# A change to a kernel

A Trainium2 kernel in raw Bass. Each change is traced through the code before it is run; then its result is given, and at the end why.

## The inputs

The reference program's inputs, by name, type and shape:

~~~text
L0_attn_hidden_states: float32 [8, 512, 128]
L0_attn_Wq: float32 [128, 1024]
L0_attn_Wk: float32 [128, 1024]
L0_attn_Wv: float32 [128, 1024]
L0_attn_Wo: float32 [1024, 128]
L0_attn_rel_bias: float32 [32, 16]
L0_ffn_Wg: float32 [8, 128]
L0_ffn_W1: float32 [8, 352, 128]
L0_ffn_W2: float32 [8, 352, 128]
L0_ffn_W3: float32 [8, 128, 352]
L0_c: float32 [8, 128]
L0_wmod: float32 [128, 768]
~~~

## The kernel

This version passes the check below. Parts that the changes do not touch are left out, as marked.

~~~python
from contextlib import ExitStack
import numpy as np
import concourse.bass as bass
from concourse import mybir
F32 = mybir.dt.float32
F32R = mybir.dt.float32r
BF16 = mybir.dt.bfloat16
ALU = mybir.AluOpType
ACT = mybir.ActivationFunctionType
P = 128
B, S, D = 8, 512, 128
H, DK = 16, 64
NP = H // 2
NT = S // P
NBUCKET, MAX_DIST = 32, 128
SAT = 91
BANDW = P + 2 * (SAT - 1)
T1W = S + (NT - 1) * P
NE, HF = 8, 352
EPS = 1e-5
HCH = [(0, 128), (128, 128), (256, 96)]
def bucket(rp):
# ... lines 23 to 47 left out
NLINE = N1 + N2
def raw(ap):
    return ap.bitcast(F32)
def band(kt):
    lo = max(0, kt * P - (SAT - 1))
    hi = min(S, kt * P + P + SAT - 1)
    return lo, hi, lo - (kt * P - (SAT - 1))
def build(nc, x, wq, wk, wv, wo, rel_bias, wg, w1, w2, w3, cT, wmod, onehot, pick, ident, flip,
          out):
    x1_dram = nc.dram_tensor("x1_dram", [B, S, D], F32, kind="Internal").ap()
    line_dram = nc.dram_tensor("line_dram", [H, NLINE], F32, kind="Internal").ap()
    line_bf_dram = nc.dram_tensor("line_bf_dram", [H, N1], BF16, kind="Internal").ap()
    far_dram = nc.dram_tensor("far_dram", [H, 2 * NT, S], F32, kind="Internal").ap()
    with ExitStack() as whole:
        def keep(name, shape, dt=F32):
            return whole.enter_context(nc.sbuf_tensor(name, shape, dt))
        g_attn = keep("g_attn", [P, B, D])
        g_ffn = keep("g_ffn", [P, B, D])
        modT = keep("modT", [P, 6, B])
        stats2 = keep("stats2", [P, B * NT, 6])
        eye = keep("eye", [P, P])
        ps = whole.enter_context(nc.psum_tensor("ps", [P, 8, 512], F32))
# ... lines 70 to 72 left out
def attention(nc, ps, x, wq, wk, wv, wo, rel_bias, cT, wmod, onehot, pick, ident, flip,
              x1_dram, line_dram, line_bf_dram, far_dram, g_attn, g_ffn, modT, stats2, eye):
    with ExitStack() as ctx:
        def sb(name, shape, dt=F32):
            return ctx.enter_context(nc.sbuf_tensor(name, shape, dt))
        def sem(name):
            return ctx.enter_context(nc.semaphore(name))
# ... lines 80 to 88 left out
        h_hi = sb("h_hi", [P, S], F32R)
        h_lo = sb("h_lo", [P, S], F32R)
        h_tmp = sb("h_tmp", [P, S])
# ... lines 92 to 108 left out
        xn = sb("xn", [P, NT, D])
# ... lines 110 to 112 left out
        rstd = sb("rstd", [P, B * NT])
        nmr = sb("nmr", [P, B * NT])
# ... lines 115 to 131 left out
        in_x = sem("in_x"); in_w = sem("in_w"); in_s = sem("in_s"); in_wo = sem("in_wo")
# ... lines 133 to 139 left out
        LINES_BF, FAR_DONE, C_REP, CLEARED = 1, 2, 3, 7
        counted = []
        def stream_sem(name, per_batch):
            s = sem(name)
            counted.append((s, per_batch))
            return s
        x_landed = stream_sem("x_landed", 16)
        xn_ready = stream_sem("xn_ready", 1)
        xt_done = stream_sem("xt_done", 1)
# ... lines 149 to 169 left out
        p_ready = stream_sem("p_ready", 4 * NP)
# ... lines 171 to 185 left out
        ST, MX = ps[:, 0:4, :], ps[:, 4:6, :]
        PV, MISC = ps[:, 6, :], ps[:, 7, :]
        MROWS = DK + NT
        def rows(h):
            return slice(DK * h, DK * h + DK)
        def others(h):
            return slice(DK * (1 - h), DK * (1 - h) + DK)
        def at(b, per_batch, c):
            return (b + 1) * per_batch + c
        FIRST, ROUND, LAST = range(0, 2), [(0, p) for p in range(2, NP)] + [(1, 0), (1, 1)], range(2, NP)
        with nc.Block() as block:
            lowered_lines = [(a, min(a + 512, NLINE + NT * S)) for a in range(0, NLINE + NT * S, 512)]
            NL = len(lowered_lines)
# ... lines 199 to 236 left out
            def _(pool):
                for s, n in counted:
                    pool.sem_inc(s, n)
                nc.gpsimd.memset(minus_ones[:, :], -1.0).then_inc(p_pool, 1)
                nc.gpsimd.memset(row_max[:, :, :], 0.0)
                for i in range(3):
                    nc.gpsimd.memset(small[:, 5 + i, :], EPS if i == 0 else 0.0).then_inc(p_pool, 1)
# ... lines 244 to 246 left out
                def step(ins):
                    n[0] += 1
                    ins.then_inc(d_chain, 1)
                    dve.wait_ge(d_chain, n[0])
# ... lines 251 to 317 left out
            def _(pe):
                pe.wait_ge(in_s, 80)
                for i, (a, e) in enumerate(lowered_lines):
                    if i >= 8:
                        pe.wait_ge(p_act, i - 7)
                    nc.tensor.matmul(ps[0:H, i % 8, 0:e - a], bias_w, onehot_sb[:, a:e],
                                     start=True, stop=True).then_inc(p_pe, 1)
                pe.wait_ge(p_dve, C_REP)
                pe.wait_ge(p_act, NL)
                for j in range(6):
                    ins = nc.tensor.matmul(ps[:, 4, j * B:(j + 1) * B], wmod_sb[:, j * D:(j + 1) * D],
                                           small[:, 4, :], start=True, stop=True)
                ins.then_inc(p_pe, 1)
                for j in range(2):
                    gate = wmod_sb[:, (2 + 3 * j) * D:(3 + 3 * j) * D]
                    for b in range(B):
                        rep = (x_in if b < 4 else x_res)[:, b % 4, :]
                        ins = nc.tensor.matmul(ps[:, 2 * j + b // 4, (b % 4) * D:(b % 4 + 1) * D],
                                               rep, gate, start=True, stop=True)
                ins.then_inc(p_pe, 1)
                pe.wait_ge(flip_bf_ready, 1)
                pe.wait_ge(in_band, 32)
                for n in range(2 * H):
                    if n >= 2:
                        pe.wait_ge(qk_done, n - 1)
                    half = n % 2 * (T1W // 2)
                    nc.tensor.matmul(ps[:, 6 + n % 2, 0:T1W // 2], flip_bf,
                                     bias_qk[:, n // 2, half:half + T1W // 2],
                                     start=True, stop=True).then_inc(qk_flip, 1)
                pe.wait_ge(mod_read, 1)
                for h in range(H):
                    if h >= 2:
                        pe.wait_ge(kq_done, h - 1)
                    nc.tensor.matmul(ps[:, 4 + h % 2, 0:BANDW], flip_sb, bias_kq[:, h, :],
                                     start=True, stop=True).then_inc(kq_flip, 1)
            @block.scalar
            def _(act):
                for i, (a, e) in enumerate(lowered_lines):
                    act.wait_ge(p_pe, i + 1)
                    nc.scalar.activation(lines[:, a:e], ps[0:H, i % 8, 0:e - a], ACT.Copy).then_inc(p_act, 1)
                act.wait_ge(p_act, NL)
                nc.scalar.activation(far_hi, lines[:, NLINE:], ACT.Copy).then_inc(p_act, 1)
                act.wait_ge(in_s, 80)
                nc.scalar.activation(small[:, 1, :], small[:, 0, :], ACT.Exp, scale=-1.0).then_inc(p_act, 1)
                act.wait_ge(stats_ready, 1)
                act.wait_ge(p_pool, 4)
                nc.scalar.activation(nmr[:, :], mean_var[:, :, 1], ACT.Sqrt,
                                     bias=small[:, 5, 0:1]).then_inc(p_act, 1)
                act.wait_ge(in_w, 48)
                for i, hi in enumerate((wqk_h[:, 0, :], wqk_h[:, 1, :], wv_h[:, :])):
                    nc.scalar.activation(hi, w_raw[:, i * H * DK:(i + 1) * H * DK], ACT.Copy).then_inc(p_act, 1)
                for n in range(2 * H):
                    act.wait_ge(qk_flip, n + 1)
                    nc.scalar.activation(
                        bias_qk[:, n // 2, n % 2 * T1W // 2:(n % 2 + 1) * T1W // 2],
                        ps[:, 6 + n % 2, 0:T1W // 2], ACT.Copy).then_inc(qk_done, 1)
        with nc.Block() as block:
# ... lines 375 to 408 left out
                def slot(b, p):
                    place_pair(b, p + 2)
# ... lines 411 to 435 left out
            def _(pool):
                def slot(b, p, outputs=True, scores=True):
                    for h in range(2 if scores else 0):
                        n = 2 * p + h
                        pr = probs[:, p % 2, h]
                        pool.wait_ge(p_ready, at(b, 4 * NP, 4 * p + 2 * h + 2))
                        pool.wait_ge(keys_summed, at(b, H, n))
                        nc.gpsimd.tensor_tensor(
                            half_sum[:, :], pr[:, 0:2, :].rearrange("p t s -> p (t s)"),
                            pr[:, 2:4, :].rearrange("p t s -> p (t s)"), ALU.add).then_inc(half_ready, 1)
                        pool.wait_ge(half_ready, at(b, H, n + 1))
                        pool.wait_ge(sum_mm, at(b, NP, p))
                        nc.gpsimd.tensor_tensor(key_sum[:, h, :], half_sum[:, 0:S], half_sum[:, S:],
                                                ALU.add).then_inc(keys_summed, 1)
                for p in FIRST:
                    slot(0, p)
                with pool.Fori(0, B - 1) as b:
                    for nb, p in ROUND:
                        slot(b + nb, p)
                for p in LAST:
                    slot(B - 1, p)
# ... lines 457 to 459 left out
                def high_tokens(b):
                    act.wait_ge(h_tmp_ready, at(b, 1, 1))
                    act.wait_ge(kq_mm, at(b, 2 * NP, 0))
                    nc.scalar.activation(h_hi[:, :], h_tmp[:, :], ACT.Copy).then_inc(h_hi_ready, 1)
# ... lines 464 to 475 left out
                def high_queries(b, p):
                    act.wait_ge(kq_mm, at(b, 2 * NP, 2 * p + 2))
                    nc.scalar.activation(q_hi[:, :], MISC, ACT.Copy, scale=0.5).then_inc(q_hi_ready, 1)
# ... lines 479 to 541 left out
                def normalise(b):
                    dve.wait_ge(x_landed, at(b, 16, 16))
                    dve.wait_ge(xt_done, at(b, 1, 0))
                    for t in range(NT):
                        at_t = bass.ds(b * NT + t, 1)
                        ins = nc.vector.tensor_scalar(xn[:, t, :], x_in[:, t, :], rstd[:, at_t],
                                                      nmr[:, at_t], ALU.mult, ALU.add)
                    ins.then_inc(xn_ready, 1)
                def modulate(b):
                    dve.wait_ge(xt_done, at(b, 1, 1))
                    dve.wait_ge(h_lo_ready, at(b, 1, 0))
                    dve.wait_ge(h_hi_ready, at(b, 1, 0))
                    nc.vector.tensor_scalar(h_tmp[:, :], MISC, modT[:, 1, bass.ds(b, 1)],
                                            modT[:, 0, bass.ds(b, 1)], ALU.mult, ALU.add).then_inc(h_tmp_ready, 1)
                def low_tokens(b):
                    dve.wait_ge(h_hi_ready, at(b, 1, 1))
                    dve.wait_ge(kq_mm, at(b, 2 * NP, 0))
                    nc.vector.tensor_tensor(h_lo[:, :], h_tmp[:, :], h_hi[:, :].bitcast(F32),
                                            ALU.subtract).then_inc(h_lo_ready, 1)
# ... lines 561 to 675 left out
            def _(pe):
                def transpose_tokens(b):
                    pe.wait_ge(xn_ready, at(b, 1, 1))
                    pe.wait_ge(q_lo_ready, at(b, NP, 0))
                    for t in range(NT):
                        ins = nc.tensor.transpose(MISC[:, t * P:(t + 1) * P], xn[:, t, :], eye[:, :])
                    ins.then_inc(xt_done, 1)
# ... lines 683 to 700 left out
                def project_queries(b, p):
                    pe.wait_ge(k_lo_ready, at(b, NP, p + 1))
                    project(p, 1)
# ... lines 704 to 717 left out
                def maxima_scores(b, p, tiles):
                    for i in tiles:
# ... lines 720 to 727 left out
                        nc.tensor.matmul(MX[:, i % 2, :], qa[:, p % 2, h, t * P:(t + 1) * P],
                                         kab[:, p % 2, h, 0, :], start=True, stop=True).then_inc(mx_mm, 1)
                def scores_a(b, p, u):
                    h, kt0 = u // 2, 2 * (u % 2)
                    pe.wait_ge(p_ready, at(b, 4 * NP, 4 * p + u - 1))
                    for kt in (kt0, kt0 + 1):
                        nc.tensor.matmul(ST[:, kt, :], kab[:, p % 2, h, 0, kt * P:(kt + 1) * P],
                                         qa[:, p % 2, h, :], start=True, stop=False)
# ... lines 736 to 744 left out
                def scores(b, p, u):
                    scores_a(b, p, u)
                    scores_b(b, p, u)
                def weighted_values(b, p, kt):
                    if kt == 0:
                        pe.wait_ge(p_ready, at(b, 4 * NP, 4 * (p + 1)))
                        pe.wait_ge(o_ready, at(b, NP, p))
                    for h in range(2):
# ... lines 753 to 755 left out
                    if kt == NT - 1:
                        ins.then_inc(pv_mm, 1)
                def denominators(b, p, following=True):
                    pe.wait_ge(keys_summed, at(b, H, 2 * (p + 1)))
                    pe.wait_ge(q_lo_ready, at(b, NP, p + 3 if following else NP))
                    if p == 5 and following:
                        pe.wait_ge(h_tmp_ready, at(b, 1, 2))
# ... lines 763 to 768 left out
                def output_projection(b):
# ... lines 770 to 774 left out
                    ins.then_inc(wo_mm, 1)
                def slot(b, p, outputs=True, ahead=True, project=True, prior=True, following=True):
                    transpose_maxima(b, p)
                    if p == 6 and project:
# ... lines 779 to 832 left out
def experts(nc, ps, wg, w1, w2, w3, x1_dram, g_ffn, modT, stats2, eye, out):
    with ExitStack() as ctx:
        def sb(name, shape, dt=F32):
            return ctx.enter_context(nc.sbuf_tensor(name, shape, dt))
        def sem(name):
            return ctx.enter_context(nc.semaphore(name))
        NC = len(HCH)
        w12_raw = sb("w12_raw", [P, 2, NE * HF])
        w12_h = sb("w12_h", [P, 2, NE * HF], F32R)
        w12_l = sb("w12_l", [P, 2, NE * HF], F32R)
        w3_sb = sb("w3_sb", [P, NC, NE, D])
        wg_sb = sb("wg_sb", [P, NE])
        mv = sb("mv", [P, B * NT, 2])
        rstd = sb("rstd2", [P, B * NT])
        nmr = sb("nmr2", [P, B * NT])
        eps = sb("eps2", [P, 1])
        iota = sb("iota", [P, NE])
        x1 = sb("x1", [P, NT, D])
        xn = sb("xn2", [P, NT, D])
        h_hi = sb("h2_hi", [P, S], F32R)
        h_lo = sb("h2_lo", [P, S], F32R)
        h_tmp = sb("h2_tmp", [P, S])
# ... lines 855 to 858 left out
        weight = sb("weight", [P, NT, NE])
        weight2 = sb("weight2", [P, NT, NE])
        act_g = sb("act_g", [P, 2, S])
        hidden = sb("hidden", [P, 2, NC, S])
        acc = sb("acc", [P, 2, NT, D])
        y_out = sb("y_out", [P, NT, D])
        in_w = sem("f_in_w"); in_x = sem("f_in_x"); chain = sem("f_chain")
        chain_seen = sem("f_chain_seen")
        v_ready = sem("f_v_ready"); r_ready = sem("f_r_ready"); p_ready = sem("f_pool")
        wh = sem("f_wh"); wl = sem("f_wl")
        xn_ready = sem("f_xn"); xt_done = sem("f_xt"); hi_ready = sem("f_hi")
        tmp_ready = sem("f_tmp"); lo_ready = sem("f_lo"); gate_mm = sem("f_gate_mm")
        g_mm = sem("f_g_mm"); u_mm = sem("f_u_mm"); silu_ready = sem("f_silu"); hid_ready = sem("f_hid")
        y_mm = sem("f_y_mm"); y_added = sem("f_y_added"); out_ready = sem("f_out"); stored = sem("f_stored")
        NU = NE * NC
        with nc.Block() as block:
            @block.sync
            def _(sp):
                sp.dma_start(wg_sb[:, :], wg).then_inc(in_w, 16)
                for c, (r0, n) in enumerate(HCH):
                    sp.dma_start(w3_sb[0:n, c, :, :], w3[r0:r0 + n]).then_inc(in_w, 16)
                for i, w in enumerate((w1, w2)):
                    sp.dma_start(w12_raw[:, i, :], w).then_inc(in_w, 16)
                with sp.Fori(0, B) as b:
                    sp.wait_ge(out_ready, b)
                    sp.dma_start(x1[:, :, :], x1_dram[bass.ds(b, 1)].rearrange("o (t p) d -> p (o t) d", p=P)
                                 ).then_inc(in_x, 16)
                    sp.wait_ge(out_ready, b + 1)
                    sp.dma_start(out[bass.ds(b, 1)].rearrange("o (t p) d -> p (o t) d", p=P), y_out[:, :, :]
                                 ).then_inc(stored, 16)
                sp.wait_ge(stored, 16 * B)
            @block.gpsimd
            def _(pool):
                nc.gpsimd.memset(eps[:, :], EPS).then_inc(p_ready, 1)
                for e in range(NE):
                    nc.gpsimd.memset(iota[:, e:e + 1], float(e)).then_inc(p_ready, 1)
            @block.scalar
            def _(act):
                act.wait_ge(v_ready, 1)
                act.wait_ge(p_ready, 1)
                nc.scalar.activation(nmr[:, :], mv[:, :, 1], ACT.Sqrt, bias=eps[:, 0:1]).then_inc(r_ready, 1)
                act.wait_ge(in_w, 96)
                for i in range(2):
                    nc.scalar.activation(w12_h[:, i, :], w12_raw[:, i, :], ACT.Copy).then_inc(wh, 1)
                with act.Fori(0, B) as b:
                    act.wait_ge(xt_done, b + 1)
                    act.wait_ge(u_mm, b * NU)
                    nc.scalar.activation(h_hi[:, :], ps[:, 6, :], ACT.Identity, scale=modT[:, 4, bass.ds(b, 1)],
                                         bias=modT[:, 3, bass.ds(b, 1)]).then_inc(hi_ready, 1)
                    for i in range(NU):
                        n = HCH[i % NC][1]
                        act.wait_ge(g_mm, b * NU + i + 1)
                        act.wait_ge(hid_ready, b * NU + max(i - 1, 0))
                        nc.scalar.activation(act_g[0:n, i % 2, :], ps[0:n, 2 * (i % 2), :], ACT.Silu
                                             ).then_inc(silu_ready, 1)
            @block.vector
            def _(dve):
                for t in range(B * NT):
                    ins = nc.vector.bn_aggr(mv[:, t, :], stats2[:, t, :])
                ins.then_inc(v_ready, 1)
                dve.wait_ge(r_ready, 1)
                nc.vector.reciprocal(rstd[:, :], nmr[:, :]).then_inc(chain, 1)
                dve.wait_ge(chain, 1)
                nc.vector.scalar_tensor_tensor(out=nmr[:, :], in0=mv[:, :, 1], scalar=EPS, in1=rstd[:, :],
                                               op0=ALU.add, op1=ALU.mult).then_inc(chain, 1)
                dve.wait_ge(chain, 2)
                nc.vector.scalar_tensor_tensor(out=nmr[:, :], in0=nmr[:, :], scalar=-0.5, in1=rstd[:, :],
                                               op0=ALU.mult, op1=ALU.mult).then_inc(chain, 1)
                dve.wait_ge(chain, 3)
                nc.vector.scalar_tensor_tensor(out=rstd[:, :], in0=nmr[:, :], scalar=1.5, in1=rstd[:, :],
                                               op0=ALU.add, op1=ALU.mult).then_inc(chain, 1)
                dve.wait_ge(chain, 4)
                nc.vector.scalar_tensor_tensor(out=nmr[:, :], in0=mv[:, :, 0], scalar=-1.0, in1=rstd[:, :],
                                               op0=ALU.mult, op1=ALU.mult).then_inc(chain, 1)
                dve.wait_ge(chain, 5)
                for i in range(2):
                    dve.wait_ge(wh, i + 1)
                    nc.vector.tensor_tensor(w12_l[:, i, :], w12_raw[:, i, :], w12_h[:, i, :].bitcast(F32),
                                            ALU.subtract).then_inc(wl, 1)
                dve.wait_ge(p_ready, 1 + NE)
                PER = 7
                with dve.Fori(0, B) as b:
                    n = [0]
                    def step(ins):
                        n[0] += 1
                        ins.then_inc(chain, 1)
                        dve.wait_ge(chain, b * PER + 5 + n[0]).then_inc(chain_seen, 1)
                    dve.wait_ge(in_x, b * 16 + 16)
                    dve.wait_ge(xt_done, b)
                    for t in range(NT):
                        ins = nc.vector.tensor_scalar(xn[:, t, :], x1[:, t, :], rstd[:, bass.ds(b * NT + t, 1)],
                                                      nmr[:, bass.ds(b * NT + t, 1)], ALU.mult, ALU.add)
                    ins.then_inc(xn_ready, 1)
                    dve.wait_ge(xt_done, b + 1)
                    dve.wait_ge(gate_mm, b)
                    nc.vector.tensor_scalar(h_tmp[:, :], ps[:, 7, :], modT[:, 4, bass.ds(b, 1)],
                                            modT[:, 3, bass.ds(b, 1)], ALU.mult, ALU.add).then_inc(tmp_ready, 1)
                    dve.wait_ge(tmp_ready, b + 1)
                    dve.wait_ge(hi_ready, b + 1)
                    dve.wait_ge(u_mm, b * NU)
                    nc.vector.tensor_tensor(h_lo[:, :], h_tmp[:, :], h_hi[:, :].bitcast(F32),
                                            ALU.subtract).then_inc(lo_ready, 1)
                    dve.wait_ge(gate_mm, b + 1)
                    step(nc.vector.tensor_copy(score[:, :, :].rearrange("p t e -> p (t e)"), ps[:, 6, 0:NT * NE]))
# ... lines 963 to 969 left out
                    for t in range(NT):
                        for k, w in enumerate((weight, weight2)):
# ... lines 972 to 974 left out
                    step(nc.vector.tensor_tensor(weight[:, :, :], weight[:, :, :], weight2[:, :, :], ALU.add))
                    def add_expert(e):
                        dve.wait_ge(y_mm, b * NE + e + 1)
                        for t in range(NT):
                            y = ps[:, 4 + e % 2, t * D:(t + 1) * D]
                            if e == 0:
                                ins = nc.vector.tensor_scalar(acc[:, 0, t, :], y, weight[:, t, 0:1], None, ALU.mult)
                            else:
                                ins = nc.vector.scalar_tensor_tensor(
                                    out=acc[:, e % 2, t, :], in0=y, scalar=weight[:, t, e:e + 1],
                                    in1=acc[:, (e - 1) % 2, t, :], op0=ALU.mult, op1=ALU.add)
                        ins.then_inc(y_added, 1)
                        dve.wait_ge(y_added, b * NE + e + 1)
                    for i in range(NU):
                        e, c = i // NC, i % NC
                        rows = HCH[c][1]
                        dve.wait_ge(silu_ready, b * NU + i + 1)
                        dve.wait_ge(u_mm, b * NU + i + 1)
                        dve.wait_ge(y_mm, b * NE + max(e - 1, 0))
                        nc.vector.tensor_tensor(hidden[0:rows, e % 2, c, :], ps[0:rows, 2 * (i % 2) + 1, :],
                                                act_g[0:rows, i % 2, :], ALU.mult).then_inc(hid_ready, 1)
                        if c == NC - 1 and e:
                            add_expert(e - 1)
                    add_expert(NE - 1)
                    dve.wait_ge(stored, b * 16)
                    gate = g_ffn[:, bass.ds(b, 1), :].to_broadcast([P, NT, D])
                    step(nc.vector.tensor_tensor(acc[:, 0, :, :], acc[:, 1, :, :], gate, ALU.mult))
                    nc.vector.tensor_tensor(y_out[:, :, :], acc[:, 0, :, :], x1[:, :, :], ALU.add).then_inc(out_ready, 1)
            @block.tensor
            def _(pe):
                pe.wait_ge(in_w, 96)
                pe.wait_ge(wl, 2)
                with pe.Fori(0, B) as b:
                    pe.wait_ge(xn_ready, b + 1)
                    for copy in range(2):
                        for t in range(NT):
                            ins = nc.tensor.transpose(ps[:, 6 + copy, t * P:(t + 1) * P], xn[:, t, :], eye[:, :])
                    ins.then_inc(xt_done, 1)
                    pe.wait_ge(lo_ready, b + 1)
                    pe.wait_ge(hi_ready, b + 1)
                    for t in range(NT):
                        ins = nc.tensor.matmul(ps[:, 6, t * NE:(t + 1) * NE], h_tmp[:, t * P:(t + 1) * P], wg_sb[:, :],
                                               start=True, stop=True)
                    ins.then_inc(gate_mm, 1)
                    def down(e):
                        pe.wait_ge(hid_ready, b * NU + NC * (e + 1))
                        pe.wait_ge(y_added, b * NE + max(e - 1, 0))
                        for t in range(NT):
                            for c, (r0, n) in enumerate(HCH):
                                ins = nc.tensor.matmul(ps[:, 4 + e % 2, t * D:(t + 1) * D],
                                                       hidden[0:n, e % 2, c, t * P:(t + 1) * P], w3_sb[0:n, c, e, :],
                                                       start=c == 0, stop=c == NC - 1)
                        ins.then_inc(y_mm, 1)
                    for i in range(NU):
                        e, c = i // NC, i % NC
                        r0, n = HCH[c]
                        pe.wait_ge(hid_ready, b * NU + max(i - 1, 0))
                        for k, s in enumerate((g_mm, u_mm)):
                            dst = ps[0:n, 2 * (i % 2) + k, :]
                            col = slice(e * HF + r0, e * HF + r0 + n)
                            nc.tensor.matmul(dst, w12_h[:, k, col], h_hi[:, :], start=True, stop=False)
                            nc.tensor.matmul(dst, w12_h[:, k, col], h_lo[:, :], start=False, stop=False)
                            nc.tensor.matmul(dst, w12_l[:, k, col], h_hi[:, :], start=False, stop=True).then_inc(s, 1)
                        if c == 0 and e:
                            down(e - 1)
                    down(NE - 1)
def kernel(L0_attn_hidden_states, L0_attn_Wq, L0_attn_Wk, L0_attn_Wv, L0_attn_Wo, L0_attn_rel_bias,
           L0_ffn_Wg, L0_ffn_W1, L0_ffn_W2, L0_ffn_W3, L0_c, L0_wmod):
    import concourse.bacc as bacc
    from concourse.bass_utils import run_bass_kernel_spmd
    def flat(w):
        return np.ascontiguousarray(np.asarray(w).transpose(2, 0, 1).reshape(D, NE * HF))
    arrays = {
        "x": L0_attn_hidden_states, "wq": L0_attn_Wq, "wk": L0_attn_Wk, "wv": L0_attn_Wv, "wo": L0_attn_Wo,
        "rel_bias": L0_attn_rel_bias, "wg": np.asarray(L0_ffn_Wg).T,
        "w1": flat(L0_ffn_W1), "w2": flat(L0_ffn_W2), "w3": np.asarray(L0_ffn_W3).transpose(2, 0, 1),
        "cT": np.asarray(L0_c).T, "wmod": L0_wmod, **shape_constants(),
    }
    arrays = {k: np.ascontiguousarray(a) for k, a in arrays.items()}
    nc = bacc.Bacc("TRN2", target_bir_lowering=False, num_devices=1, dynamic_dma_scratch_size=1024)
    args = {k: nc.dram_tensor(k, a.shape, mybir.dt.from_np(a.dtype), kind="ExternalInput").ap()
            for k, a in arrays.items()}
    out = nc.dram_tensor("out", [B, S, D], F32, kind="ExternalOutput").ap()
    build(nc, **args, out=out)
    return run_bass_kernel_spmd(nc, [arrays], core_ids=[0]).results[0]["out"]
~~~

## The check

Each version is built for the chip and then run in the instruction-level simulator with its race detector on. The run must end, and the outputs must be finite and agree with the reference within bounds. A version can fail by a data race, a semaphore race, a deadlock, NaN or inf, wrong values, a read of memory that it has not written, or a refusal by the build. The simulator fills memory that was never written with NaN and refuses most reads of bytes that still belong to an earlier tile.

## Change 1, to the kernel above

~~~diff
--- before.py
+++ after.py
@@ -837,6 +837,9 @@
         def sem(name):
             return ctx.enter_context(nc.semaphore(name))
         NC = len(HCH)
+        NU = NE * NC
+        NSLICE = 4
+        SL = NE * HF // NSLICE
         w12_raw = sb("w12_raw", [P, 2, NE * HF])
         w12_h = sb("w12_h", [P, 2, NE * HF], F32R)
         w12_l = sb("w12_l", [P, 2, NE * HF], F32R)
@@ -847,118 +850,160 @@
         nmr = sb("nmr2", [P, B * NT])
         eps = sb("eps2", [P, 1])
         iota = sb("iota", [P, NE])
-        x1 = sb("x1", [P, NT, D])
+        x1 = sb("x1", [P, 2, NT, D])
         xn = sb("xn2", [P, NT, D])
-        h_hi = sb("h2_hi", [P, S], F32R)
-        h_lo = sb("h2_lo", [P, S], F32R)
+        h_hi = sb("h2_hi", [P, 2, S], F32R)
+        h_lo = sb("h2_lo", [P, 2, S], F32R)
         h_tmp = sb("h2_tmp", [P, S])
         score = sb("score", [P, NT, NE])
         best = sb("best", [P, NT, 8])
         best_at = sb("best_at", [P, NT, 8], mybir.dt.uint32)
         best_f = sb("best_f", [P, NT, 2])
-        weight = sb("weight", [P, NT, NE])
+        weight1 = sb("weight1", [P, NT, NE])
         weight2 = sb("weight2", [P, NT, NE])
+        weight = sb("weight", [P, 2, NT, NE])
         act_g = sb("act_g", [P, 2, S])
         hidden = sb("hidden", [P, 2, NC, S])
         acc = sb("acc", [P, 2, NT, D])
+        gated = sb("gated", [P, NT, D])
         y_out = sb("y_out", [P, NT, D])
-        in_w = sem("f_in_w"); in_x = sem("f_in_x"); chain = sem("f_chain")
+        in_w12 = sem("f_in_w12"); in_w3 = sem("f_in_w3"); in_wg = sem("f_in_wg")
+        v_ready = sem("f_v_ready"); r_ready = sem("f_r_ready"); consts = sem("f_consts")
+        w_hi = sem("f_w_hi"); w_lo = sem("f_w_lo")
+        chain = sem("f_chain")
         chain_seen = sem("f_chain_seen")
-        v_ready = sem("f_v_ready"); r_ready = sem("f_r_ready"); p_ready = sem("f_pool")
-        wh = sem("f_wh"); wl = sem("f_wl")
-        xn_ready = sem("f_xn"); xt_done = sem("f_xt"); hi_ready = sem("f_hi")
-        tmp_ready = sem("f_tmp"); lo_ready = sem("f_lo"); gate_mm = sem("f_gate_mm")
-        g_mm = sem("f_g_mm"); u_mm = sem("f_u_mm"); silu_ready = sem("f_silu"); hid_ready = sem("f_hid")
-        y_mm = sem("f_y_mm"); y_added = sem("f_y_added"); out_ready = sem("f_out"); stored = sem("f_stored")
-        NU = NE * NC
+        counted = []
+        def stream_sem(name, per_batch):
+            s = sem(name)
+            counted.append((s, per_batch))
+            return s
+        x1_landed = stream_sem("f_x1_landed", 16)
+        xn_ready = stream_sem("f_xn_ready", 1)
+        xt_done = stream_sem("f_xt_done", 1)
+        tmp_ready = stream_sem("f_tmp_ready", 1)
+        hi_ready = stream_sem("f_hi_ready", 1)
+        lo_ready = stream_sem("f_lo_ready", 1)
+        gate_mm = stream_sem("f_gate_mm", 1)
+        score_read = stream_sem("f_score_read", 1)
+        g_mm = stream_sem("f_g_mm", NU)
+        u_mm = stream_sem("f_u_mm", NU)
+        silu_ready = stream_sem("f_silu_ready", NU)
+        hid_ready = stream_sem("f_hid_ready", NU)
+        y_mm = stream_sem("f_y_mm", NE)
+        y_added = stream_sem("f_y_added", NE)
+        gated_ready = stream_sem("f_gated_ready", 1)
+        out_ready = stream_sem("f_out_ready", 1)
+        stored = stream_sem("f_stored", 16)
+        def at(b, per_batch, c):
+            return (b + 1) * per_batch + c
+        X_AT, T_AT, MOD_AT, LOW_AT, GATE_AT, TOP_AT = 3, 6, 7, 9, 12, 13
+        def rounds(engine, one_round):
+            with engine.Fori(0, B // 2) as i:
+                for par in range(2):
+                    one_round(i, 2 * i + par, par)
         with nc.Block() as block:
             @block.sync
             def _(sp):
-                sp.dma_start(wg_sb[:, :], wg).then_inc(in_w, 16)
+                def load_x1(b, par, source):
+                    sp.wait_ge(out_ready, at(b, 1, -1))
+                    sp.dma_start(x1[:, par, :, :],
+                                 x1_dram[bass.ds(source, 1)].rearrange("o (t p) d -> p (o t) d", p=P)
+                                 ).then_inc(x1_landed, 16)
+                load_x1(0, 0, 0)
+                for j in range(NSLICE):
+                    for i, w in enumerate((w1, w2)):
+                        sp.dma_start(w12_raw[:, i, j * SL:(j + 1) * SL], w[:, j * SL:(j + 1) * SL]
+                                     ).then_inc(in_w12, 16)
+                    if j == 0:
+                        sp.dma_start(wg_sb[:, :], wg).then_inc(in_wg, 16)
                 for c, (r0, n) in enumerate(HCH):
-                    sp.dma_start(w3_sb[0:n, c, :, :], w3[r0:r0 + n]).then_inc(in_w, 16)
-                for i, w in enumerate((w1, w2)):
-                    sp.dma_start(w12_raw[:, i, :], w).then_inc(in_w, 16)
-                with sp.Fori(0, B) as b:
-                    sp.wait_ge(out_ready, b)
-                    sp.dma_start(x1[:, :, :], x1_dram[bass.ds(b, 1)].rearrange("o (t p) d -> p (o t) d", p=P)
-                                 ).then_inc(in_x, 16)
-                    sp.wait_ge(out_ready, b + 1)
+                    sp.dma_start(w3_sb[0:n, c, :, :], w3[r0:r0 + n]).then_inc(in_w3, 16)
+                def one_round(i, b, par):
+                    load_x1(b + 1, 1 - par, (b + 1) % B)
+                    sp.wait_ge(out_ready, at(b, 1, 1))
                     sp.dma_start(out[bass.ds(b, 1)].rearrange("o (t p) d -> p (o t) d", p=P), y_out[:, :, :]
                                  ).then_inc(stored, 16)
-                sp.wait_ge(stored, 16 * B)
+                rounds(sp, one_round)
+                sp.wait_ge(stored, at(B, 16, 0))
+                sp.wait_ge(x1_landed, at(B, 16, 16))
             @block.gpsimd
             def _(pool):
-                nc.gpsimd.memset(eps[:, :], EPS).then_inc(p_ready, 1)
+                for s, n in counted:
+                    pool.sem_inc(s, n)
+                nc.gpsimd.memset(eps[:, :], EPS).then_inc(consts, 1)
                 for e in range(NE):
-                    nc.gpsimd.memset(iota[:, e:e + 1], float(e)).then_inc(p_ready, 1)
+                    nc.gpsimd.memset(iota[:, e:e + 1], float(e)).then_inc(consts, 1)
             @block.scalar
             def _(act):
                 act.wait_ge(v_ready, 1)
-                act.wait_ge(p_ready, 1)
+                act.wait_ge(consts, 1)
                 nc.scalar.activation(nmr[:, :], mv[:, :, 1], ACT.Sqrt, bias=eps[:, 0:1]).then_inc(r_ready, 1)
-                act.wait_ge(in_w, 96)
-                for i in range(2):
-                    nc.scalar.activation(w12_h[:, i, :], w12_raw[:, i, :], ACT.Copy).then_inc(wh, 1)
-                with act.Fori(0, B) as b:
-                    act.wait_ge(xt_done, b + 1)
-                    act.wait_ge(u_mm, b * NU)
-                    nc.scalar.activation(h_hi[:, :], ps[:, 6, :], ACT.Identity, scale=modT[:, 4, bass.ds(b, 1)],
-                                         bias=modT[:, 3, bass.ds(b, 1)]).then_inc(hi_ready, 1)
-                    for i in range(NU):
-                        n = HCH[i % NC][1]
-                        act.wait_ge(g_mm, b * NU + i + 1)
-                        act.wait_ge(hid_ready, b * NU + max(i - 1, 0))
-                        nc.scalar.activation(act_g[0:n, i % 2, :], ps[0:n, 2 * (i % 2), :], ACT.Silu
-                                             ).then_inc(silu_ready, 1)
+                def high_tokens(b, par):
+                    act.wait_ge(tmp_ready, at(b, 1, 1))
+                    act.wait_ge(u_mm, at(b, NU, 1 - NU))
+                    nc.scalar.activation(h_hi[:, par, :], h_tmp[:, :], ACT.Copy).then_inc(hi_ready, 1)
+                def silu(b, i):
+                    n = HCH[i % NC][1]
+                    act.wait_ge(g_mm, at(b, NU, i + 1))
+                    act.wait_ge(hid_ready, at(b, NU, i - 1))
+                    nc.scalar.activation(act_g[0:n, i % 2, :], ps[0:n, 2 * (i % 2), :], ACT.Silu
+                                         ).then_inc(silu_ready, 1)
+                for j in range(NSLICE):
+                    act.wait_ge(in_w12, 32 * (j + 1))
+                    nc.scalar.activation(w12_h[:, :, j * SL:(j + 1) * SL], w12_raw[:, :, j * SL:(j + 1) * SL],
+                                         ACT.Copy).then_inc(w_hi, 1)
+                    if j == 0:
+                        high_tokens(0, 0)
+                silu(0, 0)
+                def one_round(i, b, par):
+                    for u in range(1, NU):
+                        silu(b, u)
+                        if u == MOD_AT:
+                            high_tokens(b + 1, 1 - par)
+                    silu(b + 1, 0)
+                rounds(act, one_round)
             @block.vector
             def _(dve):
+                steps = [0]
+                SETUP, PER = 5 + 5, 5
+                turn = [None]
+                def step(ins):
+                    steps[0] += 1
+                    done = steps[0] if turn[0] is None else SETUP + turn[0] * 2 * PER + steps[0]
+                    ins.then_inc(chain, 1)
+                    dve.wait_ge(chain, done).then_inc(chain_seen, 1)
                 for t in range(B * NT):
                     ins = nc.vector.bn_aggr(mv[:, t, :], stats2[:, t, :])
                 ins.then_inc(v_ready, 1)
                 dve.wait_ge(r_ready, 1)
-                nc.vector.reciprocal(rstd[:, :], nmr[:, :]).then_inc(chain, 1)
-                dve.wait_ge(chain, 1)
-                nc.vector.scalar_tensor_tensor(out=nmr[:, :], in0=mv[:, :, 1], scalar=EPS, in1=rstd[:, :],
-                                               op0=ALU.add, op1=ALU.mult).then_inc(chain, 1)
-                dve.wait_ge(chain, 2)
-                nc.vector.scalar_tensor_tensor(out=nmr[:, :], in0=nmr[:, :], scalar=-0.5, in1=rstd[:, :],
-                                               op0=ALU.mult, op1=ALU.mult).then_inc(chain, 1)
-                dve.wait_ge(chain, 3)
-                nc.vector.scalar_tensor_tensor(out=rstd[:, :], in0=nmr[:, :], scalar=1.5, in1=rstd[:, :],
-                                               op0=ALU.add, op1=ALU.mult).then_inc(chain, 1)
-                dve.wait_ge(chain, 4)
-                nc.vector.scalar_tensor_tensor(out=nmr[:, :], in0=mv[:, :, 0], scalar=-1.0, in1=rstd[:, :],
-                                               op0=ALU.mult, op1=ALU.mult).then_inc(chain, 1)
-                dve.wait_ge(chain, 5)
-                for i in range(2):
-                    dve.wait_ge(wh, i + 1)
-                    nc.vector.tensor_tensor(w12_l[:, i, :], w12_raw[:, i, :], w12_h[:, i, :].bitcast(F32),
-                                            ALU.subtract).then_inc(wl, 1)
-                dve.wait_ge(p_ready, 1 + NE)
-                PER = 7
-                with dve.Fori(0, B) as b:
-                    n = [0]
-                    def step(ins):
-                        n[0] += 1
-                        ins.then_inc(chain, 1)
-                        dve.wait_ge(chain, b * PER + 5 + n[0]).then_inc(chain_seen, 1)
-                    dve.wait_ge(in_x, b * 16 + 16)
-                    dve.wait_ge(xt_done, b)
-                    for t in range(NT):
-                        ins = nc.vector.tensor_scalar(xn[:, t, :], x1[:, t, :], rstd[:, bass.ds(b * NT + t, 1)],
-                                                      nmr[:, bass.ds(b * NT + t, 1)], ALU.mult, ALU.add)
+                step(nc.vector.reciprocal(rstd[:, :], nmr[:, :]))
+                step(nc.vector.scalar_tensor_tensor(out=nmr[:, :], in0=mv[:, :, 1], scalar=EPS, in1=rstd[:, :],
+                                                    op0=ALU.add, op1=ALU.mult))
+                step(nc.vector.scalar_tensor_tensor(out=nmr[:, :], in0=nmr[:, :], scalar=-0.5, in1=rstd[:, :],
+                                                    op0=ALU.mult, op1=ALU.mult))
+                step(nc.vector.scalar_tensor_tensor(out=rstd[:, :], in0=nmr[:, :], scalar=1.5, in1=rstd[:, :],
+                                                    op0=ALU.add, op1=ALU.mult))
+                step(nc.vector.scalar_tensor_tensor(out=nmr[:, :], in0=mv[:, :, 0], scalar=-1.0, in1=rstd[:, :],
+                                                    op0=ALU.mult, op1=ALU.mult))
+                def normalise(b, par, source):
+                    dve.wait_ge(x1_landed, at(b, 16, 16))
+                    dve.wait_ge(xt_done, at(b, 1, 0))
+                    for t in range(NT):
+                        at_t = bass.ds(source * NT + t, 1)
+                        ins = nc.vector.tensor_scalar(xn[:, t, :], x1[:, par, t, :], rstd[:, at_t],
+                                                      nmr[:, at_t], ALU.mult, ALU.add)
                     ins.then_inc(xn_ready, 1)
-                    dve.wait_ge(xt_done, b + 1)
-                    dve.wait_ge(gate_mm, b)
-                    nc.vector.tensor_scalar(h_tmp[:, :], ps[:, 7, :], modT[:, 4, bass.ds(b, 1)],
-                                            modT[:, 3, bass.ds(b, 1)], ALU.mult, ALU.add).then_inc(tmp_ready, 1)
-                    dve.wait_ge(tmp_ready, b + 1)
-                    dve.wait_ge(hi_ready, b + 1)
-                    dve.wait_ge(u_mm, b * NU)
-                    nc.vector.tensor_tensor(h_lo[:, :], h_tmp[:, :], h_hi[:, :].bitcast(F32),
+                def modulate(b, source):
+                    dve.wait_ge(xt_done, at(b, 1, 1))
+                    dve.wait_ge(gate_mm, at(b, 1, 0))
+                    nc.vector.tensor_scalar(h_tmp[:, :], ps[:, 7, :], modT[:, 4, bass.ds(source, 1)],
+                                            modT[:, 3, bass.ds(source, 1)], ALU.mult, ALU.add).then_inc(tmp_ready, 1)
+                def low_tokens(b, par):
+                    dve.wait_ge(hi_ready, at(b, 1, 1))
+                    nc.vector.tensor_tensor(h_lo[:, par, :], h_tmp[:, :], h_hi[:, par, :].bitcast(F32),
                                             ALU.subtract).then_inc(lo_ready, 1)
-                    dve.wait_ge(gate_mm, b + 1)
+                def top_two(b, par):
+                    dve.wait_ge(gate_mm, at(b, 1, 1))
                     step(nc.vector.tensor_copy(score[:, :, :].rearrange("p t e -> p (t e)"), ps[:, 6, 0:NT * NE]))
                     for t in range(NT):
                         ins = nc.vector.max(best[:, t, :], score[:, t, :])
@@ -968,76 +1013,128 @@
                     step(ins)
                     step(nc.vector.tensor_copy(best_f[:, :, :], best_at[:, :, 0:2]))
                     for t in range(NT):
-                        for k, w in enumerate((weight, weight2)):
+                        for k, w in enumerate((weight1, weight2)):
                             ins = nc.vector.tensor_scalar(w[:, t, :], iota[:, :], best_f[:, t, k:k + 1],
                                                           best[:, t, k:k + 1], ALU.is_equal, ALU.mult)
                     step(ins)
-                    step(nc.vector.tensor_tensor(weight[:, :, :], weight[:, :, :], weight2[:, :, :], ALU.add))
-                    def add_expert(e):
-                        dve.wait_ge(y_mm, b * NE + e + 1)
-                        for t in range(NT):
-                            y = ps[:, 4 + e % 2, t * D:(t + 1) * D]
-                            if e == 0:
-                                ins = nc.vector.tensor_scalar(acc[:, 0, t, :], y, weight[:, t, 0:1], None, ALU.mult)
-                            else:
-                                ins = nc.vector.scalar_tensor_tensor(
-                                    out=acc[:, e % 2, t, :], in0=y, scalar=weight[:, t, e:e + 1],
-                                    in1=acc[:, (e - 1) % 2, t, :], op0=ALU.mult, op1=ALU.add)
-                        ins.then_inc(y_added, 1)
-                        dve.wait_ge(y_added, b * NE + e + 1)
-                    for i in range(NU):
-                        e, c = i // NC, i % NC
-                        rows = HCH[c][1]
-                        dve.wait_ge(silu_ready, b * NU + i + 1)
-                        dve.wait_ge(u_mm, b * NU + i + 1)
-                        dve.wait_ge(y_mm, b * NE + max(e - 1, 0))
-                        nc.vector.tensor_tensor(hidden[0:rows, e % 2, c, :], ps[0:rows, 2 * (i % 2) + 1, :],
-                                                act_g[0:rows, i % 2, :], ALU.mult).then_inc(hid_ready, 1)
-                        if c == NC - 1 and e:
-                            add_expert(e - 1)
-                    add_expert(NE - 1)
-                    dve.wait_ge(stored, b * 16)
+                    nc.vector.tensor_tensor(weight[:, par, :, :], weight1[:, :, :], weight2[:, :, :],
+                                            ALU.add).then_inc(score_read, 1)
+                def hide(b, i):
+                    e, c = i // NC, i % NC
+                    n = HCH[c][1]
+                    dve.wait_ge(silu_ready, at(b, NU, i + 1))
+                    dve.wait_ge(u_mm, at(b, NU, i + 1))
+                    dve.wait_ge(y_mm, at(b, NE, e - 1))
+                    nc.vector.tensor_tensor(hidden[0:n, e % 2, c, :], ps[0:n, 2 * (i % 2) + 1, :],
+                                            act_g[0:n, i % 2, :], ALU.mult).then_inc(hid_ready, 1)
+                def add_expert(b, par, e):
+                    dve.wait_ge(y_mm, at(b, NE, e + 1))
+                    dve.wait_ge(y_added, at(b, NE, e))
+                    for t in range(NT):
+                        y = ps[:, 4 + e % 2, t * D:(t + 1) * D]
+                        if e == 0:
+                            ins = nc.vector.tensor_scalar(acc[:, 0, t, :], y, weight[:, par, t, 0:1], None, ALU.mult)
+                        else:
+                            ins = nc.vector.scalar_tensor_tensor(
+                                out=acc[:, e % 2, t, :], in0=y, scalar=weight[:, par, t, e:e + 1],
+                                in1=acc[:, (e - 1) % 2, t, :], op0=ALU.mult, op1=ALU.add)
+                    ins.then_inc(y_added, 1)
+                def output(b, par):
                     gate = g_ffn[:, bass.ds(b, 1), :].to_broadcast([P, NT, D])
-                    step(nc.vector.tensor_tensor(acc[:, 0, :, :], acc[:, 1, :, :], gate, ALU.mult))
-                    nc.vector.tensor_tensor(y_out[:, :, :], acc[:, 0, :, :], x1[:, :, :], ALU.add).then_inc(out_ready, 1)
+                    dve.wait_ge(y_added, at(b, NE, NE))
+                    nc.vector.tensor_tensor(gated[:, :, :], acc[:, 1, :, :], gate, ALU.mult).then_inc(gated_ready, 1)
+                    dve.wait_ge(gated_ready, at(b, 1, 1))
+                    dve.wait_ge(stored, at(b, 16, 0))
+                    nc.vector.tensor_tensor(y_out[:, :, :], gated[:, :, :], x1[:, par, :, :], ALU.add
+                                            ).then_inc(out_ready, 1)
+                def low_weights(j):
+                    dve.wait_ge(w_hi, j + 1)
+                    cols = slice(j * SL, (j + 1) * SL)
+                    nc.vector.tensor_tensor(w12_l[:, :, cols], w12_raw[:, :, cols],
+                                            w12_h[:, :, cols].bitcast(F32), ALU.subtract).then_inc(w_lo, 1)
+                normalise(0, 0, 0)
+                modulate(0, 0)
+                low_weights(0)
+                low_tokens(0, 0)
+                dve.wait_ge(consts, 1 + NE)
+                for j in range(1, NSLICE):
+                    low_weights(j)
+                top_two(0, 0)
+                hide(0, 0)
+                def one_round(i, b, par):
+                    if par == 0:
+                        turn[0], steps[0] = i, 0
+                    following = (b + 1) % B
+                    for u in range(1, NU + 1):
+                        hide(b, u)
+                        if u == X_AT:
+                            normalise(b + 1, 1 - par, following)
+                        if u == MOD_AT:
+                            modulate(b + 1, following)
+                        if u == LOW_AT:
+                            low_tokens(b + 1, 1 - par)
+                        if u == TOP_AT:
+                            top_two(b + 1, 1 - par)
+                        if u % NC == 2 and u > NC:
+                            add_expert(b, par, u // NC - 1)
+                    add_expert(b, par, NE - 1)
+                    output(b, par)
+                rounds(dve, one_round)
             @block.tensor
             def _(pe):
-                pe.wait_ge(in_w, 96)
-                pe.wait_ge(wl, 2)
-                with pe.Fori(0, B) as b:
-                    pe.wait_ge(xn_ready, b + 1)
-                    for copy in range(2):
-                        for t in range(NT):
-                            ins = nc.tensor.transpose(ps[:, 6 + copy, t * P:(t + 1) * P], xn[:, t, :], eye[:, :])
+                def transpose_tokens(b):
+                    pe.wait_ge(xn_ready, at(b, 1, 1))
+                    pe.wait_ge(tmp_ready, at(b, 1, 0))
+                    for t in range(NT):
+                        ins = nc.tensor.transpose(ps[:, 7, t * P:(t + 1) * P], xn[:, t, :], eye[:, :])
                     ins.then_inc(xt_done, 1)
-                    pe.wait_ge(lo_ready, b + 1)
-                    pe.wait_ge(hi_ready, b + 1)
+                def gate_scores(b):
+                    pe.wait_ge(tmp_ready, at(b, 1, 1))
+                    pe.wait_ge(score_read, at(b, 1, 0))
                     for t in range(NT):
                         ins = nc.tensor.matmul(ps[:, 6, t * NE:(t + 1) * NE], h_tmp[:, t * P:(t + 1) * P], wg_sb[:, :],
                                                start=True, stop=True)
                     ins.then_inc(gate_mm, 1)
-                    def down(e):
-                        pe.wait_ge(hid_ready, b * NU + NC * (e + 1))
-                        pe.wait_ge(y_added, b * NE + max(e - 1, 0))
-                        for t in range(NT):
-                            for c, (r0, n) in enumerate(HCH):
-                                ins = nc.tensor.matmul(ps[:, 4 + e % 2, t * D:(t + 1) * D],
-                                                       hidden[0:n, e % 2, c, t * P:(t + 1) * P], w3_sb[0:n, c, e, :],
-                                                       start=c == 0, stop=c == NC - 1)
-                        ins.then_inc(y_mm, 1)
-                    for i in range(NU):
-                        e, c = i // NC, i % NC
-                        r0, n = HCH[c]
-                        pe.wait_ge(hid_ready, b * NU + max(i - 1, 0))
-                        for k, s in enumerate((g_mm, u_mm)):
-                            dst = ps[0:n, 2 * (i % 2) + k, :]
-                            col = slice(e * HF + r0, e * HF + r0 + n)
-                            nc.tensor.matmul(dst, w12_h[:, k, col], h_hi[:, :], start=True, stop=False)
-                            nc.tensor.matmul(dst, w12_h[:, k, col], h_lo[:, :], start=False, stop=False)
-                            nc.tensor.matmul(dst, w12_l[:, k, col], h_hi[:, :], start=False, stop=True).then_inc(s, 1)
-                        if c == 0 and e:
-                            down(e - 1)
-                    down(NE - 1)
+                def chunk(b, par, i):
+                    e, c = i // NC, i % NC
+                    r0, n = HCH[c]
+                    pe.wait_ge(hid_ready, at(b, NU, i - 1))
+                    for k, s in enumerate((g_mm, u_mm)):
+                        dst = ps[0:n, 2 * (i % 2) + k, :]
+                        col = slice(e * HF + r0, e * HF + r0 + n)
+                        nc.tensor.matmul(dst, w12_h[:, k, col], h_hi[:, par, :], start=True, stop=False)
+                        nc.tensor.matmul(dst, w12_h[:, k, col], h_lo[:, par, :], start=False, stop=False)
+                        nc.tensor.matmul(dst, w12_l[:, k, col], h_hi[:, par, :], start=False, stop=True).then_inc(s, 1)
+                def down(b, e):
+                    pe.wait_ge(hid_ready, at(b, NU, NC * (e + 1)))
+                    pe.wait_ge(y_added, at(b, NE, e - 1))
+                    for t in range(NT):
+                        for c, (r0, n) in enumerate(HCH):
+                            ins = nc.tensor.matmul(ps[:, 4 + e % 2, t * D:(t + 1) * D],
+                                                   hidden[0:n, e % 2, c, t * P:(t + 1) * P], w3_sb[0:n, c, e, :],
+                                                   start=c == 0, stop=c == NC - 1)
+                    ins.then_inc(y_mm, 1)
+                transpose_tokens(0)
+                pe.wait_ge(in_wg, 16)
+                gate_scores(0)
+                pe.wait_ge(lo_ready, at(0, 1, 1))
+                pe.wait_ge(w_lo, 1)
+                chunk(0, 0, 0)
+                pe.wait_ge(w_lo, NSLICE)
+                pe.wait_ge(in_w3, 16 * NC)
+                def one_round(i, b, par):
+                    for u in range(1, NU):
+                        if u == T_AT:
+                            transpose_tokens(b + 1)
+                        if u == GATE_AT:
+                            gate_scores(b + 1)
+                        chunk(b, par, u)
+                        if u % NC == 0:
+                            down(b, u // NC - 1)
+                    pe.wait_ge(lo_ready, at(b, 1, 2))
+                    chunk(b + 1, 1 - par, 0)
+                    down(b, NE - 1)
+                rounds(pe, one_round)
 def kernel(L0_attn_hidden_states, L0_attn_Wq, L0_attn_Wk, L0_attn_Wv, L0_attn_Wo, L0_attn_rel_bias,
            L0_ffn_Wg, L0_ffn_W1, L0_ffn_W2, L0_ffn_W3, L0_c, L0_wmod):
     import concourse.bacc as bacc
~~~

### Trace

1. Hunks in order.
- Declarations: `NU`, `NSLICE = 4`, `SL = 704`. `x1`, `h_hi`, `h_lo` and `weight` get two slots; `weight1` and `gated` are new. `in_w` splits into `in_w12`, `in_w3`, `in_wg`; 17 semaphores enter `counted`; `at`, the position constants and `rounds` are added.
- SP: `load_x1(0, 0, 0)` first, eight sliced w1/w2 loads with wg after the first two, three w3 loads, then a prefetch of x1 in each round.
- Pool: `sem_inc` of each counted semaphore, then the constants.
- ACT: weights copied by slice; `h_hi` now comes from `h_tmp`; silu runs one unit ahead.
- DVE: normalise, modulate, low_tokens and top_two for b+1 inside round b.
- Second DVE hunk: weight slots, `hide`, `add_expert`, `output`, the new schedule.
- PE: one transpose set in bank 7, gate in bank 6, chunks in banks 0-3, down in banks 4-5.

2. Space. Large rows per partition: weights 3 x 22528, w3 12288, hidden 12288, x1/h_hi/h_lo/act_g/acc 4096 each, xn/h_tmp/gated/y_out 2048 each. The total is near 118 KiB with the smaller ones; adding the outer gates of 8 KiB stays far below about 208 KiB.

3. Chunk pipeline. `chunk(0, 0, 0)` waits `hid_ready >= 23`, which pool's 24 meets. Chunk i waits 24 + i - 1, so hide i-2, the last reader of its two banks, is done. At the turn, `chunk(b + 1, ..., 0)` waits at(b+1,24,-1), so hide 22 of b is done. Chunk 22 used the same banks 0 and 1. `silu` uses the same count for `act_g`. Banks 0-3 close.

4. Does the last expert deadlock? `hide(b, 24)` needs silu(b+1,0) and chunk(b+1,0). PE reaches that chunk after chunk 23 and `lo_ready >= b+3`, supplied by pool plus the b+2 calls of low_tokens through batch b+1, the last at u=9. `hide(b,24)` also needs y_mm at(b,8,7), given by down(b,6) at PE u=21. Then down(b,7) needs hides 0-23. No cycle. It writes bank 5 and waits for six added experts, so expert 5 is out of that bank. At the next batch down 0 waits at(b+1,8,-1), so expert 6 is out of bank 4.

5. Prefetched tokens. DVE normalises b+1 after hide 3, PE transposes before chunk 6, and modulate follows hide 7 with `xt_done` at(b+1,1,1). Bank 7 is rewritten only after `tmp_ready`. `h_tmp` is rewritten after `gate_mm` at(b+1,1,0); low_tokens of b has waited `hi_ready`, so ACT's read is done too. `h_hi[1-par]` waits u_mm at(b+1,24,-23): chunk 0 of b has completed, and PE matmuls complete in order, so every read by b-1 is over. `h_lo` inherits this through `hi_ready`. Bank 6 waits `score_read`. PE gate at u=12 precedes DVE top_two after hide 13. These close.

6. Is `weight` read before it has landed on DVE? top_two's write of `weight` increments only `score_read`, and DVE does not wait on it. A following `hide` increments `hid_ready` after it, PE's down waits for that, and `add_expert` waits `y_mm`. DVE is a strict FIFO whose next held operation starts after the pipe drains, and the route through PE puts a semaphore wait between the write and the read. `acc` is closed by `dve.wait_ge(y_added, at(b, NE, e))`, and `gated` by `gated_ready`.

7. Chain count. Setup has 5 steps. top_two has score copy, best, best_at, best_f and weight1/2, five if the unseen lines are as `PER = 7` implied (7 minus the two removed steps). `SETUP` = 10 includes top_two(0). Turn i adds 10, and `steps` restarts only at par 0. Turn 0 waits 11 to 20; turn 3 waits 41 to 50. The counts agree.

8. Start and end. PE gate 0 waits `in_wg`; chunk 0 needs columns 0-127 of slice 0 and waits `w_lo >= 1`; the rest wait 4. Round 7 prepares a ninth batch from source 0 by `% B`, and every read index stays in range. `sp.wait_ge(x1_landed, at(B, 16, 16))` = 160 is pool's 16 plus nine loads. `x1` slot reuse waits for output b-1 through `out_ready >= b+1`. These counts close.

9. DMA counts in the middle of a stream. SP issues
`sp.dma_start(w12_raw[:, i, j * SL:(j + 1) * SL], ...).then_inc(in_w12, 16)`
eight times with no wait between them. ACT runs `act.wait_ge(in_w12, 32 * (j + 1))`: 32, 64, 96, 128. Only 128 names all eight. Can 32 be met by increments other than those of w1 and w2 slice 0? Each of these 128-partition transfers adds sixteen separate +1 writes, one per DMA engine. If one engine of w2 slice 0 is late, 31 increments have come from slice 0, and an engine already finished with w1 slice 1 supplies the thirty-second. The Trainium skill, in DMA: Bandwidth & Descriptors, says that two DMAs in flight sharing a semaphore can fill each other's counts, and that completion is not FIFO per issuing engine. ACT would then copy unwritten columns into `w12_h`. Nothing between the issues closes this. The old code waited 96, the total of its six loads.

10. The same question for x1. `load_x1(0, 0, 0)` waits `out_ready >= 0`. The first round's `load_x1(1, 1, 1)` waits `out_ready >= 1`, which pool's increment alone meets, so SP never waits for load 0. DVE's first normalise waits `x1_landed >= 32`: pool's 16 plus 16 more, which can be 15 from load 0 and 1 from load 1. Later batches are safe: load b+1 waits for output b-1, and normalise(b) preceded that output with its own landed wait. So the fault exists only at the first pair, with twelve other loads between in issue order, which is no completion order.

11. Do pool's unordered increments open another such wait? `tmp_ready >= 1` in the first transpose could come only from pool, since DVE's increment needs that transpose through `xt_done >= 2`. `score_read >= 1` and `gate_mm >= 1` are alike, and `stored >= 16` precedes any store. `in_wg >= 16` and `in_w3 >= 48` are totals. These close.

12. Forecast. Banks, slots and counts hold, and no deadlock appears. The first fault met is `act.wait_ge(in_w12, 32)` with eight loads able to be in flight, followed by `x1_landed >= 32`. Both are waits that different increments can meet, so a semaphore race is expected. The remaining doubt is whether the check treats transfers issued by one engine as ordered; if so, the version should pass.

Verdict before the run: it fails with a semaphore race (chance of passing: 35 in 100).

### Result

The version failed with a semaphore race.

~~~text
SemaphoreRace: Activation (I-4728) waits for semaphore $161 f_in_w12 >= 32, which can be met by SP (I-4643) (incremented it to 16), SP (I-4644) (incremented it to 32) and also by SP (I-4650) (incremented it to 112), SP (I-4651) (incremented it to 128): on hardware the wait may pass after either.
~~~

## Trying a fix

Step 9 found this fault: `f_in_w12 >= 32` is ACT's first weight wait. I-4643 and I-4644 bring counts 16 and 32, so they are slice 0's loads; I-4650 and I-4651 bring 112 and 128, so slice 3's. Step 10's `x1_landed` slip is mended too.

~~~diff
--- before.py
+++ after.py
@@ -868,5 +868,6 @@
         gated = sb("gated", [P, NT, D])
         y_out = sb("y_out", [P, NT, D])
-        in_w12 = sem("f_in_w12"); in_w3 = sem("f_in_w3"); in_wg = sem("f_in_wg")
+        in_w12 = [sem(f"f_in_w12_{j}") for j in range(NSLICE)]
+        in_w3 = sem("f_in_w3"); in_wg = sem("f_in_wg")
         v_ready = sem("f_v_ready"); r_ready = sem("f_r_ready"); consts = sem("f_consts")
         w_hi = sem("f_w_hi"); w_lo = sem("f_w_lo")
@@ -907,4 +908,5 @@
                 def load_x1(b, par, source):
                     sp.wait_ge(out_ready, at(b, 1, -1))
+                    sp.wait_ge(x1_landed, at(b, 16, 0))
                     sp.dma_start(x1[:, par, :, :],
                                  x1_dram[bass.ds(source, 1)].rearrange("o (t p) d -> p (o t) d", p=P)
@@ -914,5 +916,5 @@
                     for i, w in enumerate((w1, w2)):
                         sp.dma_start(w12_raw[:, i, j * SL:(j + 1) * SL], w[:, j * SL:(j + 1) * SL]
-                                     ).then_inc(in_w12, 16)
+                                     ).then_inc(in_w12[j], 16)
                     if j == 0:
                         sp.dma_start(wg_sb[:, :], wg).then_inc(in_wg, 16)
@@ -950,5 +952,5 @@
                                          ).then_inc(silu_ready, 1)
                 for j in range(NSLICE):
-                    act.wait_ge(in_w12, 32 * (j + 1))
+                    act.wait_ge(in_w12[j], 32)
                     nc.scalar.activation(w12_h[:, :, j * SL:(j + 1) * SL], w12_raw[:, :, j * SL:(j + 1) * SL],
                                          ACT.Copy).then_inc(w_hi, 1)
~~~

Each slice semaphore now receives only its w1 and w2 loads, so 32 is a total. The new SP wait counts pool's 16 and every earlier x1 load: 16 before load 0, 32 before load 1, and 160 stays the end. It needs no later work, so no deadlock. Three more semaphores are used. The remaining risk is a second fault that the first message hid, perhaps the `weight` ordering or a pool increment. Chance of passing: 77 in 100.

The patched version passed the check.

The pass confirms that a semaphore per slice clears the reported race and that the SP wait brings no deadlock; the patched version was not run on a chip. The patch cures the fault and keeps the slicing and the prefetch. It gives up the overlap of x1 loads 0 and 1 alone, since later pairs already had that order. The `x1_landed` hunk was not tested alone, so its need is not proven.

## Why change 1 failed

A partial count is sound only when no later transfer can supply part of it. The rule is on the Trainium skill's DMA page: each of these 128-partition transfers adds sixteen separate +1 writes, and transfers in flight on one semaphore can fill each other's count. The starting kernel waited `in_w >= 96`, the total of its six loads. By that page a chip can be harmed too; no run on a chip is shown.

The trace in hindsight. Step 9 decided it: the right wait and the right mechanism. Its example takes the stray increment from slice 1, where the message names the two loads of slice 3; any later slice can supply it.

Step 7 rested partly on left-out lines for the step count of `top_two`. The result settles the doubt in step 12 for this wait: the check does not treat the increments of SP's transfers, issued with no wait between them, as ordered.

The second fault, in step 10, is closed in the patched version, where SP waits `x1_landed >= 32` before it issues load 1. The message does not report that fault, and no run isolates it. By the same DMA rule it is likely real.

To carry over. When a load is cut into slices and the consumer waits on rising partial counts of one semaphore, check whether later slices can be in flight at that wait; a count is sound when it is the total of every transfer that can have been issued by then, or when every further transfer is issued only after the counted ones have landed, as SP's new wait does for x1 load 1. Test the first prefetch pair likewise when pool's starting increment alone meets its guard.
